# A change to a kernel

A Trainium2 kernel in raw Bass. Each change is traced through the code before it is run; then its result is given, and at the end why.

## The inputs

The reference program's inputs, by name, type and shape:

~~~text
L0_attn_x: float32 [4, 2048, 256]
L0_attn_wq: float32 [256, 256]
L0_attn_bq: float32 [256]
L0_attn_wk: float32 [256, 256]
L0_attn_bk: float32 [256]
L0_attn_wv: float32 [256, 256]
L0_attn_bv: float32 [256]
L0_attn_wo: float32 [256, 256]
L0_attn_bo: float32 [256]
L0_ffn_Wg: float32 [8, 256, 256]
L0_ffn_Wu: float32 [8, 256, 256]
L0_ffn_Wd: float32 [8, 256, 256]
L0_ffn_Wr: float32 [256, 8]
L0_ffn_temperature: float32 [1]
~~~

## The kernel

This version passes the check below. Parts that the changes do not touch are left out, as marked.

~~~python
import math
from contextlib import ExitStack
import concourse.bass as bass
from concourse import mybir
F32 = mybir.dt.float32
F32R = mybir.dt.float32r
BF16 = mybir.dt.bfloat16
ALU = mybir.AluOpType
ACT = mybir.ActivationFunctionType
AX_X = mybir.AxisListType.X
P = 128
B, S, D = 4, 2048, 256
H, HD = 16, 16
E, I = 8, 256
KT = D // P
TILE = 512
BLOCKS = TILE // P
TILES_B = S // TILE
TILES = B * TILES_B
G = 4
GROUPS_B = H // G
GROUPS = B * GROUPS_B
VW = 2 * HD
EPS = 1e-5
LOW = -3.0e38
def wait_apart(engine, sem, value, passed):
    engine.wait_ge(sem, value)
    engine.sem_inc(passed, 1)
class Tally:
    def __init__(self, sem, per_tile):
        self.sem, self.per_tile, self.count = sem, per_tile, 0
# ... lines 32 to 48 left out
def ln_root(dve, chain, tile, small, var_ready, std_ready):
    var, std, rec, tmp = (small[:, n, :] for n in range(4))
    dve.wait_ge(var_ready, tile + 1)
    dve.wait_ge(std_ready, tile + 1)
    chain.up(dve.reciprocal(rec, std))
    chain.wait(dve, tile)
    chain.up(dve.tensor_tensor(tmp, var, rec, ALU.mult))
# ... lines 56 to 60 left out
    chain.up(dve.reciprocal(rec, tmp))
# ... lines 62 to 67 left out
def project(nc, ident, x_in, wq, bq, wk, bk, wv, bv, q_hi, q_lo, k_hi, k_lo, v_all):
    with ExitStack() as ctx:
        def sb(name, shape, dt=F32):
            return ctx.enter_context(nc.sbuf_tensor("pr_" + name, shape, dt))
        def sem(name):
            return ctx.enter_context(nc.semaphore("pr_" + name))
# ... lines 74 to 85 left out
        v_t = [sb(f"v{k}", [P, BLOCKS, H, VW]) for k in range(2)]
# ... lines 87 to 107 left out
        def _(sp):
# ... lines 109 to 113 left out
            for n in range(2):
                sp.dma_start(bv_row[:, n], bv.rearrange("(a n) -> a n", a=1).to_broadcast([P, D])).then_inc(consts, 16)
# ... lines 116 to 119 left out
            def store(b, t, j, k):
                sp.wait_ge(lo_ready, t * 4 + 4)
                sp.wait_ge(v_ready, t * 2 + 4)
                rows, cols = bass.ds(b * D, D), bass.ds(j * (2 * TILE) + k * TILE, TILE)
                for dram, tile, m in ((q_hi, qk_h, 0), (q_lo, qk_l, 0), (k_hi, qk_h, 2), (k_lo, qk_l, 2)):
                    sp.dma_start(dram[rows, cols].rearrange("(m p) n -> p m n", p=P),
                                 tile[k][:, m:m + 2].bitcast(F32)).then_inc(stored[k], 16)
                for i in range(BLOCKS):
                    sp.dma_start(
                        v_all[bass.ds(b * GROUPS_B, GROUPS_B),
                              bass.ds(j * (2 * TILE) + (k * TILE + i * P), P), :].rearrange("g p n -> p g n"),
                        v_t[k][:, i].rearrange("p (g h) n -> p g (h n)", h=G)).then_inc(stored[k], 16)
            def pair(b, j, load):
                for k in range(2):
                    t = b * TILES_B + j * 2 + k
                    if load:
                        sp.wait_ge(xn_ready, t * BLOCKS + BLOCKS)
                        sp.dma_start(x_t[k][:], x_in[bass.ds(b * S + j * (2 * TILE) + (k + 2) * TILE, TILE), :].rearrange(
                            "(j p) d -> p j d", p=P)).then_inc(x_landed[k], 16)
                    store(b, t, j, k)
            with sp.Fori(0, B - 1) as b:
                with sp.Fori(0, TILES_B // 2) as j:
                    pair(b, j, True)
            for j in range(TILES_B // 2):
                pair(B - 1, j, j < TILES_B // 2 - 1)
            for k in range(2):
                sp.wait_ge(stored[k], 16 * STORES * (TILES // 2 + 1))
        @block.gpsimd
        def _(pool):
            for k in range(2):
                pool.memset(v_t[k][:], 1.0).then_inc(ones, 1)
            with pool.Fori(0, B) as b:
                with pool.Fori(0, TILES_B // 2) as j:
                    for k in range(2):
                        t = b * TILES_B + j * 2 + k
                        n = b * (TILES_B // 2) + j
# ... lines 156 to 161 left out
        def _(act):
# ... lines 163 to 169 left out
            def with_bias(t, k, nth, after):
                act.wait_ge(stored[k], nth * (16 * STORES) + 16 * STORES)
                for m in range(4):
# ... lines 173 to 175 left out
                    if m == 1 and after:
                        root(t + 1)
                if after:
# ... lines 179 to 183 left out
            with act.Fori(0, TILES // 2 - 1) as it:
                for k in range(2):
                    with_bias(it * 2 + k, k, it, True)
            for k in range(2):
                with_bias(TILES - 2 + k, k, TILES // 2 - 1, k == 0)
        @block.vector
        def _(dve):
# ... lines 191 to 198 left out
            def tile(t, k, nth, after):
                if after:
# ... lines 201 to 205 left out
                for m in range(2):
                    dve.wait_ge(v_psum, t * 2 + m + 1)
                    dve.tensor_tensor(
                        v_t[k][:, 2 * m:2 * m + 2, :, 0:HD].rearrange("p j h c -> p (j h) c"),
                        ps_v[m][:].rearrange("p j (h c) -> p (j h) c", c=HD),
                        bv_row[:].rearrange("p j (h c) -> p (j h) c", c=HD), ALU.add).then_inc(v_ready, 1)
# ... lines 212 to 215 left out
            with dve.Fori(0, TILES // 2 - 1) as it:
                for k in range(2):
                    tile(it * 2 + k, k, it, True)
            for k in range(2):
                tile(TILES - 2 + k, k, TILES // 2 - 1, k == 0)
        @block.tensor
        def _(pe):
            def transpose(t, k):
                pe.wait_ge(xn_ready, t * BLOCKS + BLOCKS)
                for m in range(KT):
                    for j in range(BLOCKS):
                        ins = pe.transpose(ps_T[m][:, j * P:(j + 1) * P], xn[k][:, j, m * P:(m + 1) * P], ident[:])
                    ins.then_inc(xT_psum, 1)
            def tile(t, k, after):
# ... lines 230 to 236 left out
                if after:
                    transpose(t + 1, 1 - k)
                for m in range(2):
                    pe.wait_ge(v_ready, t * 2 + m + 1)
                    for j in range(2):
                        for c in range(KT):
                            ins = pe.matmul(ps_v[m][:, j], xnT[k][:, c, (2 * m + j) * P:(2 * m + j + 1) * P],
                                            w_sb[:, 2, c], start=(c == 0), stop=(c == KT - 1))
                    ins.then_inc(v_psum, 1)
            pe.wait_ge(consts, 16 * 7)
            transpose(0, 0)
            with pe.Fori(0, TILES // 2 - 1) as it:
                for k in range(2):
                    tile(it * 2 + k, k, True)
            tile(TILES - 2, 0, True)
            tile(TILES - 1, 1, False)
UNITS = [(j, kb, max(0, kb - BLOCKS * j) * P) for j in reversed(range(TILES_B)) for kb in range(BLOCKS * (j + 1))]
LAST = {max(u for u, x in enumerate(UNITS) if x[0] == j): j for j in range(TILES_B)}
NU = len(UNITS)
AHEAD = 2
RING = 4
# ... lines 258 to 263 stand in the diff
    items = []
    for j in reversed(range(TILES_B)):
        for h in range(0, G, 2):
            for head in (h, h + 1):
                items.append(("chunk", j, j, [(head, 3, 0, 4 * P)]))
                items.append(("chunk", j, j, [(head, 2, 0, 3 * P), (head, 0, 3 * P, P)]))
            pair = [(h, 1, 0, 2 * P), (h + 1, 1, 2 * P, 2 * P)]
            items += [("chunk", j, j, [x]) for x in pair] if (j, h) == (0, 0) else [("chunk", j, j, pair)]
        for c in reversed(range(j)):
            items += [("chunk", j, c, [(h, i, 0, TILE)]) for i in range(BLOCKS) for h in range(G)]
    for j in range(TILES_B):
        last = max(y for y, x in enumerate(items) if x[0] == "chunk" and x[1] == j)
        items.insert(min(last + 1 + LATER, len(items)), ("rows", j))
    return items
ITEMS = max_items()
NI = len(ITEMS)
FIRST_ROWS = ITEMS.index(("rows", TILES_B - 1)) + 1
LAST_CHUNK = {max(y for y, x in enumerate(ITEMS) if x[0] == "chunk" and x[1] == j): j for j in range(TILES_B)}
assert NI % BANKS == 0
ITEMS_BY = 0.93
def item_plan():
    items = [(0, y) for y in range(FIRST_ROWS, NI)] + [(1, y) for y in range(FIRST_ROWS)]
    def vector_time(y):
        return 900 if ITEMS[y][0] == "rows" else TILE + 120
    pieces = [w for u in UNITS for w in (2 * (TILE - u[2]), 2 * (TILE - u[2]), 4 * (TILE - u[2]))]
    whole, plan, at, done, spent = sum(vector_time(y) for _, y in items), [], 0, 0, 0
    for w in pieces:
        at += w
        piece = []
        while done < len(items) and (spent <= whole * at / (ITEMS_BY * sum(pieces)) or at == sum(pieces)):
            piece.append(items[done])
            spent += vector_time(items[done][1])
# ... lines 296 to 302 stand in the diff
        def sem(name):
            return ctx.enter_context(nc.semaphore("at_" + name))
        q_st = [sb(f"q{k}", [KSCORE, G, S], F32R) for k in range(2)]
        k_st = [sb(f"k{k}", [KSCORE, G, S], F32R) for k in range(2)]
        v_st = [sb(f"v{k}", [P, QB, G * VW]) for k in range(2)]
        probs = [sb(f"probs{r}", [P, G, TILE]) for r in range(RING)]
        mask = sb("mask", [P, P], BF16)
        ident16 = sb("ident16", [P, P], BF16)
        part = sb("part", [P, TILES_B, G, BLOCKS, TILES_B])
        row_max = sb("row_max", [P, G, BLOCKS])
        max_h = sb("max_h", [P, G * BLOCKS], F32R)
# ... lines 314 to 319 stand in the diff
        mask_zero = sem("mask_zero")
        passed_dve, passed_pool, passed_sp = sem("passed_dve"), sem("passed_pool"), sem("passed_sp")
        init = sem("init")
        landed = [[sem(f"landed{k}{c}") for c in range(TILES_B)] for k in range(2)]
        v_landed = [sem(f"v_landed{k}") for k in range(2)]
        item_psum = sem("item_psum")
        item_done = sem("item_done")
        max_step = sem("max_step")
        rows_saved = sem("rows_saved")
        rows_landed = [sem(f"rows_landed{j}") for j in range(TILES_B)]
        score_psum = sem("score_psum")
        exp_ready = sem("exp_ready")
        masked = sem("masked")
# ... lines 333 to 338 stand in the diff
        STORED = 2 * G * 16
        def load_quarter(sp, n, k, c):
            cols = slice(c * TILE, (c + 1) * TILE)
            rows = bass.ds(n * (G * HD), G * HD)
            for stack, halves in ((q_st[k], (q_hi, q_hi, q_lo, q_lo)), (k_st[k], (k_hi, k_lo, k_hi, k_lo))):
                for slot, dram in enumerate(halves):
                    sp.dma_start(stack[slot * HD:(slot + 1) * HD, :, cols].bitcast(F32),
                                 dram[rows, cols].rearrange("(h r) n -> r h n", r=HD)).then_inc(landed[k][c], 16)
        def load_v(sp, n, k):
            for c in range(TILES_B):
                sp.dma_start(v_st[k][:, c * BLOCKS:(c + 1) * BLOCKS],
                             v_all[bass.ds(n, 1), c * TILE:(c + 1) * TILE, :].rearrange(
                                 "a (i p) n -> p (a i) n", p=P)).then_inc(v_landed[k], 16)
        @block.sync
        def _(sp):
            def store_maxima(n, k, j):
                nth = n * TILES_B + (TILES_B - 1 - j)
                done = n * NI + (ITEMS.index(("rows", j)) + 1)
                wait_apart(sp, item_done, done, passed_sp)
                rows = bass.ds(n * P + j * (P // TILES_B), P // TILES_B)
                sp.dma_start(m_all[rows, :], max_rows[j * (P // TILES_B):(j + 1) * (P // TILES_B)].bitcast(F32)).then_inc(rows_saved, 16)
                wait_apart(sp, rows_saved, nth * 16 + 16 * (TILES_B + 1), passed_sp)
                sp.dma_start(q_st[k][KMAX:KSCORE, :, j * TILE:(j + 1) * TILE].bitcast(F32),
                             m_all[rows, :].rearrange("(a h i) n -> a h (i n)", a=2, h=G)).then_inc(rows_landed[j], 16)
            def next_quarter(n, k, c):
# ... lines 364 to 394 stand in the diff
            for n in range(2):
                for c in reversed(range(TILES_B)):
# ... lines 397 to 408 stand in the diff
        def _(pool):
            pool.memset(mask[:], 0.0).then_inc(mask_zero, 1)
            pool.wait_ge(mask_zero, 1)
            pool.affine_select(out=mask[:], in_=mask[:], compare_op=ALU.is_ge, fill=LOW,
                               base=0, pattern=[[-1, P]], channel_multiplier=1).then_inc(init, 1)
            with pool.Fori(0, GROUPS) as n:
                for u, (j, kb, first) in enumerate(UNITS):
                    if kb < BLOCKS * j:
                        continue
                    wait_apart(pool, exp_ready, n * (2 * NU) + 2 * (u + 1), passed_pool)
                    diagonal = probs[u % RING][:, :, first:first + P]
                    pool.affine_select(out=diagonal, in_=diagonal, compare_op=ALU.is_ge, fill=0.0, base=0,
                                       pattern=[[0, G], [1, P]], channel_multiplier=-1).then_inc(masked, 1)
        @block.scalar
        def _(act):
            def exponentials(n, u):
                _, _, first = UNITS[u]
                for half in range(2):
                    act.wait_ge(score_psum, n * (2 * NU) + 2 * u + half + 1)
                    act.activation(probs[u % RING][:, 2 * half:2 * half + 2, first:], ps_s[half][:, :, first:],
                                   ACT.Exp, scale=HD ** -0.5).then_inc(exp_ready, 1)
            def group(n, after=True):
                for u in range(NU):
                    if u + AHEAD < NU:
                        exponentials(n, u + AHEAD)
                    elif after:
                        exponentials(n + 1, u + AHEAD - NU)
                    if u in LAST:
                        j = LAST[u]
                        act.wait_ge(unit_done, n * NU + u + 1)
                        act.wait_ge(o_stored[j % 2], n * (2 * STORED) + STORED * ((TILES_B - 1 - j) // 2 + 1))
                        act.activation(o_sb[j % 2][:], ps_o[:], ACT.Copy).then_inc(o_ready, 1)
            act.sem_inc(o_ready, 1)
            for k in range(2):
                act.sem_inc(o_stored[k], STORED)
            for u in range(AHEAD):
                exponentials(0, u)
            with act.Fori(0, GROUPS - 1) as n:
                group(n)
            group(GROUPS - 1, after=False)
        @block.vector
        def _(dve):
            dve.sem_inc(rows_saved, 16 * TILES_B)
            dve.memset(neg_max[:], 0.0).then_inc(init, 1)
            dve.memset(part[:], LOW).then_inc(init, 1)
            dve.tensor_copy(ident16[:], ident[:]).then_inc(init, 1)
            for k in range(2):
# ... lines 456 to 463 stand in the diff
                        dve.wait_ge(rows_saved, n * (16 * TILES_B) + 16 * (TILES_B - j))
                        dve.wait_ge(item_psum, n * NI + y + 1)
                        dve.tensor_copy(max_rows[rows], ps_m[y % BANKS][rows, 0:P]).then_inc(item_done, 1)
                        continue
                    _, j, c, segments = item
                    dve.wait_ge(item_psum, n * NI + y + 1)
                    _, i, first, width = segments[0]
                    if width == segments[-1][3]:
                        h = segments[0][0]
                        dve.tensor_reduce(part[:, j, h:h + len(segments), i, c], ps_m[y % BANKS][:, first:first + len(segments) * width].rearrange(
                            "p (a n) -> p a n", n=width), AX_X, ALU.max).then_inc(item_done, 1)
                    else:
                        for h, i, first, width in segments:
                            ins = dve.tensor_reduce(part[:, j, h, i, c:c + 1], ps_m[y % BANKS][:, first:first + width], AX_X, ALU.max)
                        ins.then_inc(item_done, 1)
                    if y not in LAST_CHUNK:
                        continue
                    steps = n * (TILES_B * MAX_STEPS) + (TILES_B - 1 - j) * MAX_STEPS
                    dve.wait_ge(item_done, n * NI + y + 1)
                    dve.tensor_reduce(row_max[:].rearrange("p h i -> p (h i)"), part[:, j].rearrange("p h i c -> p (h i) c"), AX_X, ALU.max).then_inc(max_step, 1)
                    dve.wait_ge(max_step, steps + 1)
                    row = row_max[:].rearrange("p h i -> p (h i)")
                    dve.tensor_scalar(max_h[:], row, -1.0, None, ALU.mult).then_inc(max_step, 1)
                    dve.wait_ge(max_step, steps + 2)
# ... lines 488 to 493 stand in the diff
                j, kb, first = UNITS[u]
                if kb == 0 and half == 0:
                    pe.wait_ge(rows_landed[j], n * 16 + 16)
                if not very_first:
                    pe.wait_ge(exp_ready, n * (2 * NU) + (2 * u - 1 + half))
                for h in (2 * half, 2 * half + 1):
                    ins = pe.matmul(ps_s[half][:, h % 2, first:], k_st[k][:, h, kb * P:(kb + 1) * P],
                                    q_st[k][:, h, j * TILE + first:(j + 1) * TILE], start=True, stop=True)
                ins.then_inc(score_psum, 1)
            def item(n, k, pair, y):
                if y >= BANKS or not (isinstance(n, int) and n == 0):
                    pe.wait_ge(item_done, n * NI + (y - BANKS + 1))
                if ITEMS[y][0] == "rows":
                    j = ITEMS[y][1]
                    pe.wait_ge(max_step, n * (TILES_B * MAX_STEPS) + (TILES_B - j) * MAX_STEPS)
                    pe.transpose(ps_m[y % BANKS][:, 0:P], neg_max[:].rearrange("p j a n -> p (j a n)"), ident[:]).then_inc(item_psum, 1)
                    return
                _, j, c, segments = ITEMS[y]
                if j == TILES_B - 1 and segments[0][:2] == ((0, 3) if c == j else (0, 0)):
# ... lines 513 to 521 left out
            def times_v(n, k, pair, u):
                j, kb, first = UNITS[u]
                if u == 0:
                    pe.wait_ge(v_landed[k], pair * (16 * TILES_B) + 16 * TILES_B)
                if kb == 0:
                    pe.wait_ge(o_ready, n * TILES_B + (TILES_B - j))
                if kb >= BLOCKS * j:
                    pe.wait_ge(masked, n * (TILES_B * BLOCKS) + (TILES_B - 1 - j) * BLOCKS + kb - BLOCKS * j + 1)
                else:
                    pe.wait_ge(exp_ready, n * (2 * NU) + 2 * (u + 1))
                for h in range(G):
# ... lines 533 to 536 left out
            def group(n, k, pair, after=True):
                for u in range(NU):
                    for piece in range(3):
                        if piece == 2:
                            times_v(n, k, pair, u)
                        elif u + AHEAD < NU:
                            scores(n, k, u + AHEAD, piece)
                        elif after:
                            scores(n + 1, 1 - k, u + AHEAD - NU, piece)
                        for later, y in plan[3 * u + piece]:
                            if not later:
                                item(n, k, pair, y)
                            elif after:
                                item(n + 1, 1 - k, pair + k, y)
# ... lines 551 to 553 left out
            for u in range(AHEAD):
                for half in range(2):
                    scores(0, 0, u, half, very_first=u == 0)
            with pe.Fori(0, GROUPS // 2 - 1) as it:
                for k in range(2):
                    group(it * 2 + k, k, it)
            group(GROUPS - 2, 0, GROUPS // 2 - 1)
            group(GROUPS - 1, 1, GROUPS // 2 - 1, after=False)
# ... lines 562 to 565 left out
SE = SLICES // E
PASSES = ((0, 0), (0, 1), (1, 0))
STAGES = 4
HRING = 2 * SE
WEIGH_STEPS = 35
def feed(nc, ident, x_in, num_all, den_all, rec_all, wo, bo, wr, temperature, wg, wu, wd, out):
    with ExitStack() as ctx:
        def sb(name, shape, dt=F32):
            return ctx.enter_context(nc.sbuf_tensor("fe_" + name, shape, dt))
        def sem(name):
            return ctx.enter_context(nc.semaphore("fe_" + name))
        def ps(name, shape):
            return ctx.enter_context(nc.psum_tensor("fe_ps" + name, shape, F32))
        wo_sb = sb("wo", [P, KT, D])
        bo_row = sb("bo", [P, D])
        wr_sb = sb("wr", [P, KT, E])
        temp = sb("temp", [P, 1])
        temp_r = sb("temp_r", [P, 1])
# ... lines 584 to 590 stand in the diff
        stats = sb("stats", [P, BLOCKS, 6])
        moments = sb("moments", [P, BLOCKS, 2])
        small = sb("small", [P, 4, BLOCKS])
        x2 = sb("x2", [P, BLOCKS, D])
        x2_f = sb("x2f", [P, KT, TILE])
        x2_s = [[sb(f"x2s{k}{n}", [P, KT, TILE], F32R) for n in range(2)] for k in range(2)]
        z, den1, inh, zone, dist, fb, rest, top1, top2, order = (
            sb(name, [P, BLOCKS, E]) for name in "z den1 inh zone dist fb rest top1 top2 order".split())
        total, none = sb("total", [P, BLOCKS]), sb("none", [P, BLOCKS])
        w = [sb(f"w{k}", [P, BLOCKS, E]) for k in range(2)]
        silu = [sb(f"silu{k}", [P, TILE]) for k in range(2)]
        h_f = [sb(f"h_f{k}", [P, TILE]) for k in range(2)]
        h_s = [[sb(f"h{r}{n}", [P, TILE], F32R) for n in range(2)] for r in range(HRING)]
        ps_x = [ps(f"x{m}", [P, TILE]) for m in range(2)]
        ps_g = [ps(f"g{m}", [P, TILE]) for m in range(2)]
        ps_u = [ps(f"u{m}", [P, TILE]) for m in range(2)]
        ps_d = [ps(f"d{m}", [P, 2, D]) for m in range(2)]
        logits = ps_x[0][:, 0:BLOCKS * E].rearrange("p (j e) -> p j e", e=E)
# ... lines 609 to 612 left out
        x_landed, num_landed, den_landed = sem("x_landed"), sem("num_landed"), sem("den_landed")
        rec_ready = sem("rec_ready")
        rec_saved = sem("rec_saved")
        rec_landed = sem("rec_landed")
# ... lines 617 to 621 left out
        passed, passed_pool, passed_sp = sem("passed"), sem("passed_pool"), sem("passed_sp")
# ... lines 623 to 625 left out
        x2_split = sem("x2_split")
        r_psum = sem("r_psum")
        step_sem = sem("step")
        z_ready, exps = sem("z_ready"), sem("exps")
        w_ready = sem("w_ready")
        gu_psum = sem("gu_psum")
        silu_ready = sem("silu_ready")
        h_ready = sem("h_ready")
        h_high = sem("h_high")
        h_low = sem("h_low")
        down_psum = sem("down_psum")
        added = sem("added")
        out_stored = [sem(f"out_stored{k}") for k in range(2)]
        block = ctx.enter_context(nc.Block())
        PAIRS = TILES // 2 - 1
        @block.sync
        def _(sp):
            def load(b, i, t):
# ... lines 644 to 662 stand in the diff
            sp.dma_start(wo_sb[:], wo.rearrange("(k p) n -> p k n", p=P)).then_inc(consts, 16)
            sp.dma_start(bo_row[:], bo.rearrange("(a n) -> a n", a=1).to_broadcast([P, D])).then_inc(consts, 16)
# ... lines 665 to 686 stand in the diff
            for k in range(2):
                sp.wait_ge(out_stored[k], 16 * (TILES // 2))
        @block.gpsimd
        def _(pool):
            def divided(t):
                pool.wait_ge(x_landed, t * 16 + 16)
                pool.tensor_tensor(x_t[:], x_t[:], bo_row[:].unsqueeze(1).to_broadcast([P, BLOCKS, D]),
                                   ALU.add).then_inc(xb_ready, 1)
                pool.wait_ge(num_landed, t * 16 + 16)
                pool.wait_ge(rec_landed, t * (16 * H) + 16 * H)
                for c in range(KT):
                    pool.tensor_tensor(num[:, c], num[:, c], rec[:, c], ALU.mult).then_inc(att_ready, 1)
            def split(t, k):
                for c in range(KT):
                    wait_apart(pool, xT_ready, t * KT + c + 1, passed_pool)
                    pool.tensor_copy(x2_s[k][0][:, c], x2_f[:, c]).then_inc(x2_split, 1)
                    pool.wait_ge(x2_split, t * (2 * KT) + 2 * c + 1)
                    pool.tensor_tensor(x2_s[k][1][:, c], x2_f[:, c], x2_s[k][0][:, c].bitcast(F32), ALU.subtract).then_inc(x2_split, 1)
# ... lines 705 to 716 left out
            with pool.Fori(0, PAIRS) as it:
                for k in range(2):
                    t = it * 2 + (k + 2)
# ... lines 720 to 722 left out
        def _(act):
# ... lines 724 to 740 left out
            def tile(t, k, very_first=False, after=True):
                for s in range(SLICES):
                    act.wait_ge(gu_psum, t * SLICES + s + 1)
                    act.activation(silu[s % 2][:], ps_g[s % 2][:], ACT.Silu).then_inc(silu_ready, 1)
                    if very_first and s < E - STAGES:
                        high(s + STAGES)
                    if not after:
# ... lines 748 to 758 left out
            high(1)
            transposed(0)
            exp_z(0)
            exp_dist(0, 0)
            high(2)
            high(3)
            tile(0, 0, very_first=True)
            with act.Fori(0, PAIRS) as it:
                for k in range(2):
                    tile(it * 2 + (k + 1), 1 - k)
            tile(TILES - 1, 1, after=False)
        @block.vector
        def _(dve):
            chain = Tally(chain_sem, LN_CHAIN)
            step = Tally(step_sem, WEIGH_STEPS)
            tt, ts = dve.tensor_tensor, dve.tensor_scalar
            def do(t, instruction):
                step.up(instruction)
# ... lines 777 to 785 stand in the diff
                    dve.wait_ge(out_stored[k], stored * 16)
                for m in range(2):
                    dve.wait_ge(y_psum, t * 2 + m + 1)
                    tt(x1[k][:, 2 * m:2 * m + 2], ps_x[m][:].rearrange("p (j d) -> p j d", d=D),
                       x_t[:, 2 * m:2 * m + 2], ALU.add).then_inc(x1_ready, 1)
            def logits_out(t):
                dve.wait_ge(r_psum, t + 1)
                ts(z[:], logits, temp_r[:, 0:1], None, ALU.mult).then_inc(z_ready, 1)
            def distance(t):
                step.start()
                dve.wait_ge(exps, t * 3 + 1)
                do(t, ts(den1[:], den1[:], 1.0, None, ALU.add))
                do(t, dve.reciprocal(inh[:], den1[:]))
                do(t, ts(zone[:], inh[:], LOWER, None, ALU.is_ge))
                do(t, dve.scalar_tensor_tensor(out=zone[:], in0=inh[:], scalar=UPPER, in1=zone[:], op0=ALU.is_le, op1=ALU.mult))
                do(t, ts(inh[:], inh[:], CENTER, None, ALU.subtract))
                dve.scalar_tensor_tensor(out=dist[:], in0=inh[:], scalar=-1.0, in1=inh[:], op0=ALU.mult, op1=ALU.max).then_inc(z_ready, 1)
            def largest(t, mask):
# ... lines 804 to 820 left out
            def normalise(t, x):
                do(t, dve.tensor_reduce(total[:], x[:], AX_X, ALU.add))
                do(t, ts(total[:], total[:], 1e-8, None, ALU.max))
                do(t, dve.reciprocal(total[:], total[:]))
# ... lines 825 to 833 left out
            def hidden(t, s, very_first):
                g, r = t * SLICES + s, s % HRING
                if not (very_first and s < 2):
# ... lines 837 to 840 left out
                if s % SE == 0 and not (very_first and s < HRING):
# ... lines 842 to 845 left out
            def add_expert(t, k, e, very_first=False):
                for m in range(2):
                    dve.wait_ge(down_psum, t * (2 * E) + 2 * e + m + 1)
                    if not (very_first and e == 0):
                        dve.wait_ge(added, t * (2 * E) + 2 * e + m - 1)
                    for j in (2 * m, 2 * m + 1):
                        ins = dve.scalar_tensor_tensor(out=x1[k][:, j], in0=ps_d[m][:, j % 2], scalar=w[k][:, j, e:e + 1],
                                                       in1=x1[k][:, j], op0=ALU.mult, op1=ALU.add)
                    ins.then_inc(added, 1)
            def tile(t, k, stored, very_first=False, after=True):
                for s in range(SLICES):
                    hidden(t, s, very_first)
                    if s == 1 and not very_first:
                        add_expert(t - 1, 1 - k, E - 1)
                    if s >= 3 and s % 2 == 1:
                        add_expert(t, k, (s - 3) // 2, very_first)
                    if s == 0:
                        fallback(t)
                    if s == 2:
# ... lines 865 to 872 stand in the diff
                        dve.wait_ge(x1_ready, t * 2 + 4)
                        chain.start()
                        ln_variance(dve, chain, t + 1, passed, x1[1 - k], stats, moments, small, var_ready)
                    if s == 8:
                        ln_root(dve, chain, t + 1, small, var_ready, std_ready)
                        chain.end()
                        ln_scale(dve, x1[1 - k], moments, small, x2, x2_ready)
                    if s == 13:
                        logits_out(t + 1)
                    if s == 14:
                        distance(t + 1)
                    if s == 15:
                        zone_weights(t + 1, 1 - k)
            dve.wait_ge(consts, 16 * 4)
            dve.reciprocal(temp_r[:], temp[:]).then_inc(w_ready, 1)
# ... lines 888 to 894 stand in the diff
            ln_variance(dve, chain, 0, passed, x1[0], stats, moments, small, var_ready)
            ln_root(dve, chain, 0, small, var_ready, std_ready)
            chain.end()
            ln_scale(dve, x1[0], moments, small, x2, x2_ready)
# ... lines 899 to 904 stand in the diff
                    tile(it * 2 + (k + 1), 1 - k, it + 1)
            tile(TILES - 1, 1, None, after=False)
            add_expert(TILES - 1, 1, E - 1)
        @block.tensor
        def _(pe):
            def project_out(t):
                if not isinstance(t, int) or t > 0:
                    pe.wait_ge(z_ready, t * 2 - 1)
                pe.wait_ge(att_ready, t * KT + KT)
                for m in range(2):
                    for j in range(2):
                        first = (2 * m + j) * P
                        for c in range(KT):
                            ins = pe.matmul(ps_x[m][:, j * D:(j + 1) * D], num[:, c, first:first + P], wo_sb[:, c],
                                            start=c == 0, stop=c == KT - 1)
                    ins.then_inc(y_psum, 1)
            def transpose(t):
                pe.wait_ge(x2_ready, t * BLOCKS + BLOCKS)
                for m in range(KT):
                    for j in range(BLOCKS):
                        ins = pe.transpose(ps_x[m][:, j * P:(j + 1) * P], x2[:, j, m * P:(m + 1) * P], ident[:])
# ... lines 926 to 933 left out
            def gate_up(t, k, s, very_first=False):
# ... lines 935 to 937 left out
                if very_first and s % SE == 0:
                    pe.wait_ge(low_ready, e + 1)
                if not (very_first and s < 2):
# ... lines 941 to 947 left out
            def down(t, e, very_first):
                pe.wait_ge(h_low, t * SLICES + SE * (e + 1))
                for m in range(2):
                    if not (very_first and e == 0):
# ... lines 952 to 959 left out
            def tile(t, k, very_first=False, after=True):
                for e in range(E):
                    for s in range(SE * (e + 1), SE * (e + 2)):
                        if s < SLICES:
                            gate_up(t, k, s, very_first)
                        elif after:
                            gate_up(t + 1, 1 - k, s - SLICES)
                    if after and e == 1:
                        project_out(t + 1)
                    if after and e == 4:
                        transpose(t + 1)
                    if after and e == 5:
                        router(t + 1)
                    down(t, e, very_first)
            pe.wait_ge(consts, 16 * 4)
            project_out(0)
            transpose(0)
            router(0)
            for s in range(SE):
                gate_up(0, 0, s, very_first=True)
            tile(0, 0, very_first=True)
            with pe.Fori(0, PAIRS) as it:
                for k in range(2):
                    tile(it * 2 + (k + 1), 1 - k)
            tile(TILES - 1, 1, after=False)
def build(nc, x, wq, bq, wk, bk, wv, bv, wo, bo, wg, wu, wd, wr, temperature, out):
    def scratch(name, shape):
        return nc.dram_tensor(name, shape, F32, kind="Internal").ap()
# ... lines 988 to 994 stand in the diff
        ident = ctx.enter_context(nc.sbuf_tensor("ident", [P, P], F32))
        made = ctx.enter_context(nc.semaphore("ident_made"))
        with nc.Block() as block:
            @block.gpsimd
            def _(pool):
                pool.memset(ident[:], 0.0).then_inc(made, 1)
                pool.wait_ge(made, 1)
                pool.affine_select(out=ident[:], in_=ident[:], compare_op=ALU.not_equal, fill=1.0, base=0,
# ... lines 1003 to 1009 stand in the diff
def kernel(**inputs):
    import numpy as _np
    import concourse.bacc as _bacc
    from concourse import mybir as _mybir
    from concourse.bass_utils import run_bass_kernel_spmd as _run
    nc = _bacc.Bacc("TRN2", target_bir_lowering=False, num_devices=1)
    arrays, args = {}, []
    for name in _INS:
        a = _np.ascontiguousarray(inputs[name])
        arrays[f"in_{name}_dram"] = a
        args.append(nc.dram_tensor(f"in_{name}_dram", a.shape, _mybir.dt.from_np(a.dtype), kind="ExternalInput").ap())
    args.append(nc.dram_tensor("out_0_dram", (B, S, D), _mybir.dt.float32, kind="ExternalOutput").ap())
    build(nc, *args)
    r = _run(nc, [arrays], core_ids=[0])
    return r.results[0]["out_0_dram"]
~~~

## The check

Each version is built for the chip and then run in the instruction-level simulator with its race detector on. The run must end, and the outputs must be finite and agree with the reference within bounds. A version can fail by a data race, a semaphore race, a deadlock, NaN or inf, wrong values, a read of memory that it has not written, or a refusal by the build. The simulator fills memory that was never written with NaN and refuses most reads of bytes that still belong to an earlier tile. The race detector takes semaphore waits and drains, with what follows from them, as order. Queue order serves between TensorE's matmuls and transposes, except in the row-tile case below; on another engine it does not order a compute instruction's write after an earlier compute instruction's read, whatever the distance. It also counts as data races, when nothing orders them, two engines on one PSUM bank and 32-partition quadrant, reads included; two matmuls from different row tiles of one tiling mode into one bank and quadrant; and two Pool instructions in which different Q7 cores both read or both write the same 16 partitions, the cores being counted from each operand's start partition. A wait on an engine's compute instruction covers its earlier compute instructions. Most reads of SBUF or PSUM bytes last written under another tensor's name are refused, padding included.

## Change 1, to the kernel above

~~~diff
--- before.py
+++ after.py
@@ -258,6 +258,7 @@
 QB = S // P
 LATER = 4
 BANKS = 3
+RECIPROCALS = 80
 KMAX = P - 2
 KSCORE = P
 def max_items():
@@ -296,7 +297,9 @@
             done += 1
         plan.append(piece)
     return plan
-def attend(nc, ident, q_hi, q_lo, k_hi, k_lo, v_all, m_all, num_all, den_all):
+def sums(dram, n):
+    return dram[bass.ds(n * G, G), :].rearrange("h (a n) -> (h a) n", n=G * S // P)
+def attend(nc, ident, q_hi, q_lo, k_hi, k_lo, v_all, m_all, num_all, den_all, rec_all):
     with ExitStack() as ctx:
         def sb(name, shape, dt=F32):
             return ctx.enter_context(nc.sbuf_tensor("at_" + name, shape, dt))
@@ -314,6 +317,7 @@
         neg_max = sb("neg_max", [P, TILES_B, 2, G * BLOCKS])
         max_rows = sb("max_rows", [P, P], F32R)
         o_sb = [sb(f"o{k}", [P, TILE]) for k in range(2)]
+        den = sb("den", [P, G * S // P])
         ps_s = [ctx.enter_context(nc.psum_tensor(f"at_pss{m}", [P, 2, TILE], F32)) for m in range(2)]
         ps_m = [ctx.enter_context(nc.psum_tensor(f"at_psm{m}", [P, TILE], F32)) for m in range(BANKS)]
         ps_o = ctx.enter_context(nc.psum_tensor("at_pso", [P, TILE], F32))
@@ -333,6 +337,8 @@
         unit_done = sem("unit_done")
         o_ready = sem("o_ready")
         o_stored = [sem(f"o_stored{k}") for k in range(2)]
+        den_landed = sem("den_landed")
+        rec_ready, rec_saved = sem("rec_ready"), sem("rec_saved")
         block = ctx.enter_context(nc.Block())
         QUARTER = 8 * 16
         MAX_STEPS = 4
@@ -364,31 +370,44 @@
                 last = max(u for u, x in enumerate(UNITS) if x[0] == c)
                 wait_apart(sp, score_psum, n * (2 * NU) + 2 * (last + 1), passed_sp)
                 load_quarter(sp, n + 2, k, c)
-            def store_output(n, b, g, j):
+            def store_output(n, j):
                 wait_apart(sp, o_ready, n * TILES_B + (TILES_B - j + 1), passed_sp)
                 for h in range(G):
                     sp.dma_start(num_all[bass.ds(n * (G * HD) + h * HD, HD), j * TILE:(j + 1) * TILE],
                                  o_sb[j % 2][h * VW:h * VW + HD]).then_inc(o_stored[j % 2], 16)
-                    sp.dma_start(den_all[bass.ds(b * (TILES_B * H) + (j * H + g * G + h), 1), :],
+                    sp.dma_start(den_all[bass.ds(n * G + h, 1), j * TILE:(j + 1) * TILE],
                                  o_sb[j % 2][h * VW + HD:h * VW + HD + 1]).then_inc(o_stored[j % 2], 16)
-            def group(n, k, b, g, load=True, after=True):
+            def load_sums(n):
+                for m in range(2):
+                    sp.wait_ge(o_stored[m], n * (2 * STORED) + 3 * STORED)
+                if not isinstance(n, int) or n > 0:
+                    wait_apart(sp, rec_saved, n * 16, passed_sp)
+                sp.dma_start(den[:], sums(den_all, n)).then_inc(den_landed, 16)
+            def store_reciprocals(n):
+                sp.wait_ge(rec_ready, n + 1)
+                sp.dma_start(sums(rec_all, n), den[:]).then_inc(rec_saved, 16)
+            def group(n, k, load=True, after=True, very_first=False):
                 store_maxima(n, k, 2)
                 if load:
                     next_quarter(n, k, 3)
-                store_output(n, b, g, 3)
+                store_output(n, 3)
+                if not very_first:
+                    load_sums(n - 1)
                 store_maxima(n, k, 1)
                 store_maxima(n, k, 0)
                 if load:
                     next_quarter(n, k, 2)
-                store_output(n, b, g, 2)
+                store_output(n, 2)
+                if not very_first:
+                    store_reciprocals(n - 1)
                 if load:
                     next_quarter(n, k, 1)
                 if after:
                     store_maxima(n + 1, 1 - k, 3)
-                store_output(n, b, g, 1)
+                store_output(n, 1)
                 if load:
                     next_quarter(n, k, 0)
-                store_output(n, b, g, 0)
+                store_output(n, 0)
                 if load:
                     load_v(sp, n + 2, k)
             sp.wait_ge(init, 8)
@@ -397,12 +416,14 @@
                     load_quarter(sp, n, n, c)
                 load_v(sp, n, n)
             store_maxima(0, 0, 3)
-            with sp.Fori(0, B - 1) as b:
-                for g in range(GROUPS_B):
-                    group(b * GROUPS_B + g, g % 2, b, g)
-            for g in range(GROUPS_B):
-                last = g >= GROUPS_B - 2
-                group((B - 1) * GROUPS_B + g, g % 2, B - 1, g, load=not last, after=g < GROUPS_B - 1)
+            group(0, 0, very_first=True)
+            group(1, 1)
+            with sp.Fori(1, GROUPS // 2 - 1) as it:
+                for k in range(2):
+                    group(it * 2 + k, k)
+            group(GROUPS - 2, 0, load=False)
+            group(GROUPS - 1, 1, load=False, after=False)
+            sp.wait_ge(rec_saved, 16 * (GROUPS - 1))
             for k in range(2):
                 sp.wait_ge(o_stored[k], STORED * (2 * GROUPS + 1))
         @block.gpsimd
@@ -456,8 +477,11 @@
                 dve.memset(q_st[k][4 * HD:, :, :].bitcast(F32), 0.0).then_inc(init, 1)
                 dve.memset(k_st[k][4 * HD:, :, :].bitcast(F32), 1.0).then_inc(init, 1)
             dve.wait_ge(init, 8)
-            with dve.Fori(0, GROUPS) as n:
+            def group(n, very_first=False):
                 for y, item in enumerate(ITEMS):
+                    if y == RECIPROCALS and not very_first:
+                        dve.wait_ge(den_landed, n * 16)
+                        dve.reciprocal(den[:], den[:]).then_inc(rec_ready, 1)
                     if item[0] == "rows":
                         j = item[1]
                         rows = slice(j * (P // TILES_B), (j + 1) * (P // TILES_B))
@@ -488,6 +512,9 @@
                     dve.tensor_copy(neg_max[:, j, 0], max_h[:].bitcast(F32)).then_inc(max_step, 1)
                     dve.scalar_tensor_tensor(out=neg_max[:, j, 1], in0=row, scalar=-1.0, in1=max_h[:].bitcast(F32),
                                              op0=ALU.mult, op1=ALU.subtract).then_inc(max_step, 1)
+            group(0, very_first=True)
+            with dve.Fori(1, GROUPS) as n:
+                group(n)
         @block.tensor
         def _(pe):
             def scores(n, k, u, half, very_first=False):
@@ -584,7 +611,7 @@
         stage = [sb(f"stage{n}", [P, 3, KT, I]) for n in range(STAGES)]
         w_ex = [sb(f"w_ex{n}", [P, E, 3, KT, I], F32R) for n in range(2)]
         num = sb("num", [P, KT, TILE])
-        den = sb("den", [P, H * TILE // P])
+        den = sb("den", [P, G * S // P])
         rec = sb("rec", [P, KT, TILE])
         x_t = sb("x", [P, BLOCKS, D])
         x1 = [sb(f"x1{k}", [P, BLOCKS, D]) for k in range(2)]
@@ -644,19 +671,13 @@
                 if not isinstance(t, int) or t > 0:
                     sp.wait_ge(x1_ready, t * 2)
                     sp.wait_ge(y_psum, t * 2)
-                heads = bass.ds(t * H, H)
-                sp.dma_start(den[:], den_all[heads, :].rearrange("h (a n) -> (h a) n", n=H * TILE // P)).then_inc(den_landed, 16)
+                for h in range(H):
+                    row = (h * HD) % P
+                    sp.dma_start(rec[row:row + HD, h * HD // P, :],
+                                 rec_all[bass.ds(b * H + h, 1), i * TILE:(i + 1) * TILE].to_broadcast([HD, TILE])).then_inc(rec_landed, 16)
                 sp.dma_start(num[:], num_all[bass.ds(b * D, D), i * TILE:(i + 1) * TILE].rearrange(
                     "(c p) n -> p c n", p=P)).then_inc(num_landed, 16)
                 sp.dma_start(x_t[:], x_in[bass.ds(t * TILE, TILE), :].rearrange("(j p) d -> p j d", p=P)).then_inc(x_landed, 16)
-            def spread(t):
-                sp.wait_ge(rec_ready, t + 1)
-                sp.dma_start(rec_all[bass.ds(t * H, H), :].rearrange("h (a n) -> (h a) n", n=H * TILE // P), den[:]).then_inc(rec_saved, 16)
-                sp.wait_ge(rec_saved, t * 16 + 16)
-                for h in range(H):
-                    row = (h * HD) % P
-                    sp.dma_start(rec[row:row + HD, h * HD // P, :],
-                                 rec_all[bass.ds(t * H + h, 1), :].to_broadcast([HD, TILE])).then_inc(rec_landed, 16)
             def store(t, k):
                 sp.wait_ge(added, t * (2 * E) + 2 * E)
                 sp.dma_start(out[bass.ds(t * TILE, TILE), :].rearrange("(j p) d -> p j d", p=P), x1[k][:]).then_inc(out_stored[k], 16)
@@ -665,22 +686,23 @@
             sp.dma_start(wr_sb[:], wr.rearrange("(k p) n -> p k n", p=P)).then_inc(consts, 16)
             sp.dma_start(temp[:], temperature.rearrange("(a n) -> a n", a=1).to_broadcast([P, 1])).then_inc(consts, 16)
             load(0, 0, 0)
-            spread(0)
+            sp.dma_start(den[:], sums(den_all, GROUPS - 1)).then_inc(den_landed, 16)
             for e in range(E):
                 if e >= STAGES:
                     sp.wait_ge(low_ready, e - STAGES + 1)
                 for n, matrix in enumerate((wg, wu, wd)):
                     sp.dma_start(stage[e % STAGES][:, n], matrix[e].rearrange("(c p) i -> p c i", p=P)).then_inc(staged[e % STAGES], 16)
+            sp.wait_ge(rec_ready, 1)
+            sp.dma_start(sums(rec_all, GROUPS - 1), den[:]).then_inc(rec_saved, 16)
+            sp.wait_ge(rec_saved, 16)
             for t in range(1, TILES_B):
                 load(0, t, t)
-                spread(t)
                 if t >= 2:
                     store(t - 2, t % 2)
             with sp.Fori(1, B) as b:
                 for i in range(TILES_B):
                     t = b * TILES_B + i
                     load(b, i, t)
-                    spread(t)
                     store(t - 2, i % 2)
             for t in (TILES - 2, TILES - 1):
                 store(t, t % 2)
@@ -777,9 +799,6 @@
                 step.wait(dve, t)
             def over(column):
                 return column.unsqueeze(2).to_broadcast([P, BLOCKS, E])
-            def divisor(t):
-                dve.wait_ge(den_landed, t * 16 + 16)
-                dve.reciprocal(den[:], den[:]).then_inc(rec_ready, 1)
             def residual(t, k, stored):
                 dve.wait_ge(xb_ready, t + 1)
                 if stored is not None:
@@ -865,8 +884,6 @@
                         weights(t, k)
                     if not after:
                         continue
-                    if s == 0:
-                        divisor(t + 1)
                     if s == 6:
                         residual(t + 1, 1 - k, stored)
                     if s == 7:
@@ -888,7 +905,6 @@
             for e in range(E):
                 dve.memset(order[:, :, e], float(E - e)).then_inc(w_ready, 1)
             dve.wait_ge(w_ready, E + 1)
-            divisor(0)
             residual(0, 0, None)
             dve.wait_ge(x1_ready, 2)
             chain.start()
@@ -899,6 +915,8 @@
             logits_out(0)
             distance(0)
             zone_weights(0, 0)
+            dve.wait_ge(den_landed, 16)
+            dve.reciprocal(den[:], den[:]).then_inc(rec_ready, 1)
             tile(0, 0, None, very_first=True)
             with dve.Fori(0, PAIRS) as it:
                 for k in range(2):
@@ -988,7 +1006,7 @@
     q_hi, q_lo, k_hi, k_lo = (scratch(name, (B * D, S)) for name in ("q_hi", "q_lo", "k_hi", "k_lo"))
     v_all = scratch("v_all", (B * GROUPS_B, S, G * VW))
     num_all = scratch("num_all", (B * D, S))
-    den_all, rec_all = (scratch(name, (TILES * H, TILE)) for name in ("den_all", "rec_all"))
+    den_all, rec_all = (scratch(name, (B * H, S)) for name in ("den_all", "rec_all"))
     m_all = scratch("m_all", (GROUPS * P, P))
     x_in, y_out = x.rearrange("b s d -> (b s) d"), out.rearrange("b s d -> (b s) d")
     with ExitStack() as ctx:
@@ -1003,7 +1021,7 @@
                                    pattern=[[-1, P]], channel_multiplier=1).then_inc(made, 1)
                 pool.wait_ge(made, 2)
         project(nc, ident, x_in, wq, bq, wk, bk, wv, bv, q_hi, q_lo, k_hi, k_lo, v_all)
-        attend(nc, ident, q_hi, q_lo, k_hi, k_lo, v_all, m_all, num_all, den_all)
+        attend(nc, ident, q_hi, q_lo, k_hi, k_lo, v_all, m_all, num_all, den_all, rec_all)
         feed(nc, ident, x_in, num_all, den_all, rec_all, wo, bo, wr, temperature, wg, wu, wd, y_out)
 _INS = ["L0_attn_x", "L0_attn_wq", "L0_attn_bq", "L0_attn_wk", "L0_attn_bk", "L0_attn_wv", "L0_attn_bv",
         "L0_attn_wo", "L0_attn_bo", "L0_ffn_Wg", "L0_ffn_Wu", "L0_ffn_Wd", "L0_ffn_Wr", "L0_ffn_temperature"]
~~~

### Trace

1. The diff, hunk by hunk.
 - `RECIPROCALS = 80`: an index into `ITEMS`.
 - `sums(dram, n)`: a view of 4 rows of 2048 as 128 x 64. `attend` gains `rec_all`.
 - attend gains SBUF `den` [128, 64] and semaphores `den_landed`, `rec_ready`, `rec_saved`.
 - sync queue: `store_output(n, j)` uses a new `den_all` layout. `load_sums` and `store_reciprocals` are new, and `group` calls them. The loop becomes groups 0 and 1, Fori(1, 7) by pairs, then 14 and 15, plus a final wait.
 - DVE: `group(n, very_first)` has a reciprocal at y == 80. Group 0 is peeled, then Fori(1, 16).
 - feed: `den` stays [128, 64], `load` reads `rec_all` directly, and `spread` and `divisor` go. One load, reciprocal and store handles group 15.
 - build: `den_all` and `rec_all` become (64, 2048), and `rec_all` is passed to attend.

2. Shapes and space. `G * S // P` = 4*2048/128 = 64, so "h (a n) -> (h a) n" gives a = 32 and 128 rows of 64 contiguous values. The last view starts at row 15*4 = 60 and ends at 64. In SBUF, attend grows by 256 bytes per partition. Its large tensors are q 64 KiB, k 64 KiB, v 16, probs 32 and o 4, with about 3 more of small ones: near 183 against the 208 usable. No trouble there.

3. Layout of `den_all`. The write goes to row n*4 + h, columns j*512 on. With n = b*4 + g, that is row b*16 + g*4 + h = b*H + head. The feed reads `rec_all[bass.ds(b * H + h, 1), i * TILE:...]`, the same row and column scheme. The values line up.

4. Can `load_sums(n)` read rows before their stores have landed? Each `store_output` posts 8*16 = 128 = STORED on `o_stored[j % 2]`, and the scalar queue seeds STORED. After group n each semaphore holds STORED*(2n+3), exactly the waited value. `store_output(n+1, 3)` is issued earlier and also adds to `o_stored[1]`. However, ScalarE waited for `o_stored[1]` at (n+1)*2*STORED + STORED before its `o_ready` increment, and the sync queue waited for that `o_ready`. So the older stores had landed before the new ones were issued. `o_stored[0]` has no newer stores yet. Both waits are sound.

5. Reuse of `den` in attend. `load_sums(1)` waits `rec_saved` 16, the store of group 0's reciprocals. `store_reciprocals(m)` waits `rec_ready` m+1. DVE in group n waits `den_landed` n*16, which is the load of sums n-1. The counts 16, 32, ... match one load per group from group 1 on. The data order is closed by these three semaphores.

6. Progress: when does DVE reach its new wait, and what must have happened by then? This needs positions in `ITEMS`.
 Chunks for j = 3: the diagonal gives 2*(4+1) = 10 and off-diagonal 3*16 = 48, so 58. For j = 2: 10+32 = 42. For j = 1: 10+16 = 26. For j = 0: 11, because the (0, 0) pair is split. The sum is 137, and four rows items make 141, which satisfies `NI % BANKS == 0`.
 Insertions run in order j = 0, 1, 2, 3. j = 0 is capped at 137. j = 1: last 125, inserted at 130. j = 2: last 99, inserted at 104. j = 3: last 57, inserted at 62, which pushes the others up. Final indices: rows 3 at 62, rows 2 at 105, rows 1 at 132, rows 0 at 140.
 Item 80 therefore lies among the j = 2 chunks, 25 items before the rows item of j = 2.

7. Sync queue by hand. Group 0 is `very_first`: `store_maxima(0, 0, 2)` waits `item_done` 106, and DVE's group 0 skips the new wait, so this moves. Before `store_output(0, 1)` it runs `store_maxima(1, 1, 3)`, waiting 141 + 63 = 204, which DVE reaches in group 1 at y = 62. Group 0 finishes its stores if PE is free to finish group 0. PE's items ahead for group 1 stop at y = 62 (`FIRST_ROWS` = 63), below 80, so it is.
 Group 1 then begins with `store_maxima(n, k, 2)`:
 `done = n * NI + (ITEMS.index(("rows", j)) + 1)` = 141 + 106 = 247, then `wait_apart(sp, item_done, done, passed_sp)`.
 Only after that, `next_quarter(1, 1, 3)` and `store_output(1, 3)`, comes `load_sums(0)`, the first increment of `den_landed`.

8. DVE by hand, group 1. Items 0 to 79 each raise `item_done` once: the equal-width branch, the else branch through its last `ins`, and the rows branch each carry one `.then_inc(item_done, 1)`. The value is 141 + 80 = 221. At y == 80, `dve.wait_ge(den_landed, n * 16)` asks for 16. Its only source in attend is `load_sums`, and feed's semaphore has the "fe_" prefix.
 DVE needs `load_sums(0)`. The sync queue needs `item_done` 247 before that load, and 247 needs DVE items 80 to 105 of group 1. Each waits for the other.

9. Could anything else open the cycle? No printed sem_inc touches `item_done`, and DVE's own wait `item_done, n * NI + y + 1` before the row maxima fits a count without a seed. The first-trip exemption covers only group 0. The printed sync `group` body has no earlier load. The wait sits in each engine's straight instruction stream, so no timing avoids it. PE would also stop at item 83 of group 1, which waits for `item_done` 141+81 = 222, leaving the rest of group 1 unfinished.

10. The remaining places, briefly. In feed, `load(b, i, t)` keeps `x1_ready` and `y_psum` waits at t*2, which cover PE's and DVE's earlier reads. Pool's readings of `rec` precede `att_ready`, on which `y_psum` depends. Sums of group 15 are read only after attend's final `o_stored` waits. Reciprocals for batch 3 need `rec_saved` 16, and that wait precedes the later loads. `load(0, 0, 0)` needs only batch 0 rows, saved in attend and covered by the wait for `rec_saved` 16*15. These places hold on the printed lines.

11. Weighing. Operands are legal, space suffices, and the data order is sound wherever it is reached. The fault is one of progress: group 1's reciprocal at item 80 waits for a load queued behind a wait for item 105. It occurs on every schedule, in the second group, before any feed code. The forecast is a deadlock in attend, with sync at `item_done` 247 and DVE at `den_landed` 16.

Verdict before the run: it deadlocks (chance of passing: 2 in 100).

### Result

The version deadlocked.

~~~text
DeadlockException: Deadlock detected!
simulate(): machine quiescent with 25 timeline(s) still parked — deadlock:
  Core 0: DVE waits for SP, SP waits for DVE.
  The program has branches, so an instruction said to be still to come may never run.
  Core 0: DVE is stuck at I-3461 (Reciprocal, kernel.py:484): at_den_landed (Sem150) is 0 and must be >= 16. SP I-1153 (DMACopy, kernel.py:385) would add 16, but comes 23 instructions after I-1126, where SP is stuck; 4 more instructions would add to it.
  Core 0: SP is stuck at I-1126 (EventSemaphore, just before kernel.py:365): at_item_done (Sem136) is 221 and must be >= 247. DVE I-3117 (TensorReduce, kernel.p
~~~

## Trying a fix

Steps 7 and 8 found it: DVE's `at_den_landed` 0 against 16 and SP's `at_item_done` 221 against 247 are their cycle, set off by `RECIPROCALS = 80`. A repair by moving the index must put the reciprocal after every item that `load_sums` needs, those ahead of PE's unit 15 included.

~~~diff
--- before.py
+++ after.py
@@ -259,5 +259,5 @@
 LATER = 4
 BANKS = 3
-RECIPROCALS = 80
+RECIPROCALS = 136
 KMAX = P - 2
 KSCORE = P
~~~

`load_sums(n - 1)` needs item 105 and `store_output(n, 3)`. By `item_plan`, PE issues items to 127 before `times_v` of unit 15, so `item_done` must reach 125 within the group; 136 clears that. `store_reciprocals` comes after item 140, so `rec_ready` is in time. The hand count of the plan and left-out lines carry some risk, as do the feed and semaphore orders that the deadlock hid, but the printed ones hold. Chance of passing: 88 in 100.

The patched version passed the check.

The run confirms that the cycle is gone and that the plain waits on `o_stored` and `rec_ready` pass as they stand; the patched version was not run on a chip. The patch cures the fault and adds no wait. The number 136 is not derived from `ITEMS`, so a change to the items or to `item_plan` needs the count again. Another place to mend, not run, is `load_sums(n - 1)` ahead of `store_maxima(n, k, 2)`. The bound of 125 was not tested alone.

## Why change 1 failed

The rule comes from the code: each engine meets its waits in its own stream's order, and a semaphore rises only when its increment is reached. Before the change the DVE item list in attend had no wait on a load that the sync queue issues behind later items.

A chip would hang too (not run): the code alone closes the circle, and the Trainium skill's "Debugging Trainium Hangs" lists unsatisfiable semaphore waits as a cause.

The trace in hindsight. Steps 6 to 8 decided it, and they hold: the positions in `ITEMS`, then the sync queue and DVE followed by hand.

The failing run settled only the deadlock. The patched version passed with step 4's waits unchanged, so its "Both waits are sound" stands. Step 10's feed claims were not reached in the failing run and lean partly on left-out lines; the patched version ran through feed and showed no fault there. The trace looked at PE's item 83 but did not count how many items PE must issue before `store_output(n, 3)` can go out; a repair by moving the index needs that count as well.

To carry over. When a wait is added inside one engine's unrolled item list, compute the item index at which it stands and the highest item that the supplying queue, and any engine which that queue waits for, must see before the increment; the wait must stand after that item.
